# A change to a kernel

A Trainium2 kernel in Tile. Each change is traced through the code before it is run; then its result is given, and at the end why.

## The reference

~~~python
import numpy as np
import jax
import jax.numpy as jnp
def _softmax(x, axis=-1):
    return jax.nn.softmax(x, axis=axis)
def _gelu(x):
    return jax.nn.gelu(x, approximate=True)
def _silu(x):
    return jax.nn.silu(x)
def _sigmoid(x):
    return jax.nn.sigmoid(x)
def _layernorm(x, axis=-1, eps=1e-05):
    m = jnp.mean(x, axis=axis, keepdims=True)
    v = jnp.var(x, axis=axis, keepdims=True)
    return (x - m) / jnp.sqrt(v + eps)
def _scatter_add(tgt, idx, src, axis=0):
    return tgt.at[idx].add(src)
def _segment_sum(src, seg, n):
    return jax.ops.segment_sum(src, seg, n)
kernel_name = 'mk_adaln_ffn_d1_seqx_r2_178a76'
def setup_inputs(seed: int=0):
    np.random.seed(seed)
    _w = jnp.asarray
    def _rec_inputs():
        import jax
        import jax.numpy as jnp
        _rk = jax.random.key(seed)
        x = -0.000125 + 0.9999 * jax.random.normal(jax.random.fold_in(_rk, 1), (2, 2048, 512), jnp.float32)
        _lenS = 2048 - jax.random.randint(jax.random.fold_in(_rk, 7), (2,), 0, max(1, 2048 // 4) + 1, jnp.int32)
        _lenS2 = 2048 - jax.random.randint(jax.random.fold_in(_rk, 8), (2,), 0, max(1, 2048 // 4) + 1, jnp.int32)
        cond_1024 = 0.00513981 + 1.0024 * jax.random.normal(jax.random.fold_in(_rk, 11), (2, 512), jnp.float32)
        return (x, cond_1024)
    x, cond_1024 = _rec_inputs()
    def _L0_cond_setup():
        import jax, jax.numpy as jnp
        import numpy as np
        IN_FEATURES = 512
        OUT_FEATURES = 512
        BATCH = 32
        SEQ = 512
        EPS = 1e-08
        key = jax.random.key(seed)
        k1, k2, k3 = jax.random.split(key, 3)
        Efou = jax.random.normal(k1, (BATCH, SEQ, IN_FEATURES), dtype=jnp.float32)
        y = jax.random.normal(k2, (BATCH, IN_FEATURES), dtype=jnp.float32)
        weight = jax.random.normal(k3, (IN_FEATURES, OUT_FEATURES), dtype=jnp.float32)
        return {'Efou': Efou, 'y': y, 'weight': weight}
    _L0_cond_all = _L0_cond_setup()
    _L0_cond_in = {k: v for k, v in _L0_cond_all.items() if k in ('weight',)}
    del _L0_cond_all
    def _L0_ffn_setup():
        import jax, jax.numpy as jnp
        import numpy as np
        D_MODEL = 512
        HIDDEN = 2048
        N_ROUTING = 2
        key = jax.random.key(seed)
        ks = jax.random.split(key, 10)
        s = 0.02
        x = jax.random.normal(ks[0], (4, 2048, D_MODEL), dtype=jnp.float32)
        gate_w = jax.random.normal(ks[1], (N_ROUTING, D_MODEL), dtype=jnp.float32) * s
        w1 = jax.random.normal(ks[2], (N_ROUTING, D_MODEL, HIDDEN), dtype=jnp.float32) * s
        b1 = jax.random.normal(ks[3], (N_ROUTING, HIDDEN), dtype=jnp.float32) * s
        w2 = jax.random.normal(ks[4], (N_ROUTING, HIDDEN, D_MODEL), dtype=jnp.float32) * s
        b2 = jax.random.normal(ks[5], (N_ROUTING, D_MODEL), dtype=jnp.float32) * s
        sw1 = jax.random.normal(ks[6], (D_MODEL, HIDDEN), dtype=jnp.float32) * s
        sb1 = jax.random.normal(ks[7], (HIDDEN,), dtype=jnp.float32) * s
        sw2 = jax.random.normal(ks[8], (HIDDEN, D_MODEL), dtype=jnp.float32) * s
        sb2 = jax.random.normal(ks[9], (D_MODEL,), dtype=jnp.float32) * s
        return {'x': x, 'gate_w': gate_w, 'w1': w1, 'b1': b1, 'w2': w2, 'b2': b2, 'sw1': sw1, 'sb1': sb1, 'sw2': sw2, 'sb2': sb2}
    _L0_ffn_all = _L0_ffn_setup()
    _L0_ffn_in = {k: v for k, v in _L0_ffn_all.items() if k in ('gate_w', 'w1', 'b1', 'w2', 'b2', 'sw1', 'sb1', 'sw2', 'sb2')}
    del _L0_ffn_all
    return {'x': x, 'cond_1024': cond_1024, 'L0_cond_weight': _L0_cond_in['weight'], 'L0_ffn_gate_w': _L0_ffn_in['gate_w'], 'L0_ffn_w1': _L0_ffn_in['w1'], 'L0_ffn_b1': _L0_ffn_in['b1'], 'L0_ffn_w2': _L0_ffn_in['w2'], 'L0_ffn_b2': _L0_ffn_in['b2'], 'L0_ffn_sw1': _L0_ffn_in['sw1'], 'L0_ffn_sb1': _L0_ffn_in['sb1'], 'L0_ffn_sw2': _L0_ffn_in['sw2'], 'L0_ffn_sb2': _L0_ffn_in['sb2']}
def reference(x, cond_1024, L0_cond_weight, L0_ffn_gate_w, L0_ffn_w1, L0_ffn_b1, L0_ffn_w2, L0_ffn_b2, L0_ffn_sw1, L0_ffn_sb1, L0_ffn_sw2, L0_ffn_sb2):
    import jax
    import jax.numpy as jnp
    def _L0_cond_ref(Efou, y, weight):
        import jax, jax.numpy as jnp
        import numpy as np
        IN_FEATURES = 512
        OUT_FEATURES = 512
        BATCH = 32
        SEQ = 512
        EPS = 1e-08
        scale = 1.0 / np.sqrt(np.float32(weight.shape[0]))
        ys = y * scale
        d = jax.lax.rsqrt(jnp.einsum('bi,io->bo', ys * ys, weight * weight) + EPS)
        out = jnp.einsum('bsi,io->bso', Efou * ys[:, None, :], weight) * d[:, None, :]
        return out
    def _L0_ffn_ref(x, gate_w, w1, b1, w2, b2, sw1, sb1, sw2, sb2):
        import jax, jax.numpy as jnp
        import numpy as np
        D_MODEL = 512
        HIDDEN = 2048
        N_ROUTING = 2
        B, S, D = x.shape
        xf = x.reshape(-1, D)
        gate_scores = xf @ gate_w.T
        gate_probs = jax.nn.softmax(gate_scores, axis=-1)
        top1 = jnp.argmax(gate_probs, axis=-1)
        one_hot = jax.nn.one_hot(top1, N_ROUTING, dtype=xf.dtype)
        masked = xf[None, :, :] * one_hot.T[:, :, None]
        h = jax.nn.relu(jnp.einsum('end,edh->enh', masked, w1) + b1[:, None, :])
        expert_out = jnp.einsum('enh,ehd->end', h, w2) + b2[:, None, :]
        routing_output = expert_out.sum(axis=0)
        shared = jax.nn.relu(xf @ sw1 + sb1) @ sw2 + sb2
        return (routing_output + shared).reshape(B, S, D)
    x = x + _L0_ffn_ref(_L0_cond_ref(x, cond_1024, L0_cond_weight), L0_ffn_gate_w, L0_ffn_w1, L0_ffn_b1, L0_ffn_w2, L0_ffn_b2, L0_ffn_sw1, L0_ffn_sb1, L0_ffn_sw2, L0_ffn_sb2)
    return x
_drawn_inputs = setup_inputs
def setup_inputs(seed=0):
    import zlib
    import numpy as np
    out = dict(_drawn_inputs(seed))
    spreads = {}
    factors = {'L0_ffn_b1': 3.619, 'L0_ffn_sb1': 4.866, 'L0_ffn_sb2': 3.102}
    for name, (base, spread) in spreads.items():
        noise = np.random.default_rng([zlib.crc32(name.encode()), seed]).standard_normal(out[name].shape)
        drawn = base * np.exp(spread * noise) if base else spread * noise
        out[name] = jnp.asarray(drawn.astype(out[name].dtype))
    for name, factor in factors.items():
        out[name] = (out[name] * factor).astype(out[name].dtype)
    return out
~~~

## The kernel

This version passes the check below. Parts that the changes do not touch are left out, as marked.

~~~python
import math
from contextlib import ExitStack
import concourse.bass as bass
import concourse.tile as tile
from concourse import mybir
from concourse.bass import ts
from concourse._compat import with_exitstack
F32 = mybir.dt.float32
I32 = mybir.dt.int32
AF = mybir.ActivationFunctionType
ALU = mybir.AluOpType
@with_exitstack
# ... lines 13 to 27 left out
):
    nc = tc.nc
    P = 128
    D, N = xT.shape
    B = condT.shape[2]
    E = gate.shape[0]
    H = sw1.shape[1]
    assert E == 2
    KD = D // P
    K2 = KD // 2
    T = 512
    NT = N // T
    TPB = NT // B
    NB = N // P
    HC = H // P
    H2 = HC // 2
    GC = 4
    NG = H // (GC * P)
    U = 2 * T
    NU = N // U
    NLARGE = NU - 1
# ... lines 49 to 57 left out
    add, sub = ALU.add, ALU.subtract
    ctx.enter_context(tc.manual_schedule())
    box = {}
    const = ctx.enter_context(tc.tile_pool(name="const", bufs=1))
    wpool = ctx.enter_context(tc.tile_pool(name="wpool", bufs=3))
    work = ctx.enter_context(tc.tile_pool(name="work", bufs=1))
    dram = ctx.enter_context(tc.tile_pool(name="dram", bufs=1, space=bass.MemoryType.DRAM))
    psum = ctx.enter_context(tc.tile_pool(name="psum", bufs=4, space=bass.MemoryType.PSUM))
    def bank(tag, name):
        return psum.tile([P, T], F32, tag=tag, name=name)
    def io(name, shape=None):
        return work.tile(shape or [P, D], F32, tag="io", name=name, bufs=4)
    zs_all = work.tile([P, 7, K2, T], F32, tag="zs", name="zs_all")
    B11, T1, T2, T4, B21, B22, B12 = range(7)
    def zslot(i, W=T):
        return zs_all[:, i].rearrange("p k w -> p (k w)")[:, : K2 * W].rearrange("p (k w) -> p k w", k=K2)
    zD = dram.tile([N + P, D], F32, name="zD")
    zTD = [dram.tile([P, KD, U], F32, name=f"zTD{u}") for u in range(NU)]
# ... lines 76 to 85 stand in the diff
    zeroC = dram.tile([E, P, KD], F32, name="zeroC")
    cond_sb = const.tile([P, KD, B], F32, name="cond_sb")
    nc.sync.dma_start(cond_sb, condT)
    cw_sb = wpool.tile([P, KD, D], F32, tag="w2", name="cw_sb")
    cw_v = cw.rearrange("(k p) o -> p k o", p=P)
    xT_v = xT.rearrange("(k p) n -> p k n", p=P)
    xt = {}
    def load_xT(u):
        xt[u] = work.tile([P, KD, U], F32, tag=f"h{u % 2}", name=f"xt{u}")
        for t in range(2):
            nc.sync.dma_start(xt[u][:, :, ts(t, T)], xT_v[:, :, u * U + t * T : u * U + (t + 1) * T])
# ... lines 97 to 99 left out
    half = K2 * P
# ... lines 101 to 110 left out
    b2_sb = wpool.tile([P, D], F32, tag="w1", name="b2_sb")
    nc.scalar.dma_start(b2_sb[: E + 1, :], b2)
    load_xT(1)
    gate_sb = wpool.tile([P, E, D], F32, tag="w1", name="gate_sb")
    nc.sync.dma_start(gate_sb, gate.unsqueeze(0).to_broadcast([P, E, D]))
    idle = bank("pa", "idle")
    for _ in range(9):
# ... lines 118 to 124 left out
    before = const.tile([P, P], F32, name="before")
# ... lines 126 to 140 left out
    def sums(o, a11, a12, a21, a22):
        s1, s2, s3, s4 = o
        nc.vector.tensor_add(s1, a21, a22)
        nc.vector.tensor_sub(s2, s1, a11)
        nc.vector.tensor_sub(s3, a11, a21)
        nc.vector.tensor_sub(s4, a12, s2)
# ... lines 147 to 152 left out
        for part in parts:
# ... lines 154 to 161 left out
    cwS = {0: wpool.tile([P, 4, K2, K2 * P], F32, tag="w2", name="cwS0")}
    cw2 = wpool.tile([P, KD, D], F32, tag="w2", name="cw2")
    dd = const.tile([P, KD, B], F32, name="dd")
    bsum = const.tile([P, KD], F32, name="bsum")
    def modulation_parts():
# ... lines 167 to 186 left out
        nc.vector.tensor_scalar(nt, nt, -0.5, 1.5, ALU.mult, add)
        nc.vector.tensor_mul(dd, d0, nt)
        yield
        pb = bank("pa", "pb")
        for o in range(KD):
            nc.tensor.matmul(
                pb[:, o : o + 1], b2_sb[: E + 1, ts(o, P)], ones[: E + 1, :1], start=True, stop=True
            )
        nc.vector.tensor_copy(bsum, pb[:, :KD])
# ... lines 196 to 250 stand in the diff
    def zeros_add(e, q, r):
        if q == 0:
            part[e] = work.tile([P, D], F32, tag="zrow", name=f"part{e}", bufs=2)
        for i in range(4):
            s = rb1[:, e, i * H4 + q : i * H4 + q + 1]
            if q == 0 and i == 0:
                nc.vector.tensor_scalar_mul(part[e], r[:, i, :], s)
            else:
                nc.vector.scalar_tensor_tensor(part[e], r[:, i, :], s, part[e], ALU.mult, add)
        if q == H4 - 1:
            zero_late.append(lambda: zeros_end(e))
    def zeros_end(e):
        pc = bank("pa", f"pcr{e}")
        nc.tensor.matmul(pc[:1, :D], ones[:, :1], part[e], start=True, stop=True)
        row = io(f"crow{e}")
        nc.vector.tensor_copy(row[:1, :], pc[:1, :D])
        nc.gpsimd.dma_start(zeroR[1 - e].unsqueeze(0), row[:1, :])
        pc = bank("pa", f"pcc{e}")
        for o in range(KD):
            nc.tensor.matmul(pc[:, o : o + 1], part[e][:, ts(o, P)], ones[:, :1], start=True, stop=True)
# ... lines 271 to 296 stand in the diff
    score = const.tile([P, NB], F32, name="score")
    mask = const.tile([P, NB], F32, name="mask")
    zt = {}
    def rows_of(u, j, tag="pa"):
        pt = bank(tag, f"pt{u}_{j}")
        for k in range(KD):
            nc.tensor.transpose(pt[:, ts(k, P)], zt[u][:, k, ts(j, P)], ident)
        zr = io(f"zr{u}_{j}")
        nc.scalar.copy(zr, pt)
        junk = work.tile([P, D], F32, tag="zp", name=f"junk{u}_{j}")
        c = u * (U // P) + j
        nc.vector.scalar_tensor_tensor(
            junk, zr, 1.0, gdiff, ALU.mult, ALU.mult, accum_out=score[:, c : c + 1],
        )
        nc.gpsimd.dma_start(zD[ts(c, P), :], zr)
    def z_sums(W=T):
        z = [zslot(i, W) for i in range(7)]
        nc.vector.tensor_sub(z[T1], z[B12], z[B11])
# ... lines 315 to 320 stand in the diff
    lo, hi, t0, t1 = slice(0, K2), slice(K2, KD), slice(0, T), slice(T, U)
    def z_unit(u):
        b = u * U // (N // B)
        x_ = xt[u]
        z_ = zt[u] = work.tile([P, KD, U], F32, tag=f"h{2 + u % 2}", name=f"zt{u}")
        rows = list(range(U // P)) if u > 0 else []
        a11, a12, a21, a22 = halves(cws[:, b])
        s1, s2, s3, s4 = (cwS[b][:, i] for i in range(4))
        x11, x12, x21, x22 = x_[:, lo, t0], x_[:, lo, t1], x_[:, hi, t0], x_[:, hi, t1]
        x1, x2, x4 = (
            work.tile([P, K2, T], F32, tag=tag, name=f"x{i}_{u}", bufs=2)
            for i, tag in ((1, "cr"), (2, "cr"), (4, "cs"))
        )
        def product(tag, j, a, x, ps=None):
            start = ps is None
            if rows:
                rows_of(u - 1, rows.pop(0), "po" if j in (6, 7, 4, 3) else "pa")
            if start:
                ps = [bank(tag, f"z{j}_{u}_{i}") for i in range(K2)]
            for k in range(K2):
                for i in range(K2):
                    nc.tensor.matmul(
                        ps[i], a[:, k, ts(i, P)], x[:, k, :],
                        start=(start and k == 0), stop=(k == K2 - 1), skip_group_check=not start,
                    )
            return ps
        def temps(tag):
            return [work.tile([P, T], F32, tag=tag, name=f"z{tag}{u}_{i}", bufs=2) for i in range(K2)]
        def scaled(o, i, k):
            nc.scalar.mul(o, i, dd[:, k, b : b + 1])
        c1, u2, u3 = temps("s1"), temps("u2"), temps("u3")
        p1 = product("po", 1, a11, x11)
# ... lines 353 to 378 left out
        if u == 0:
            p5 = product("po", 5, s1, x1)
            next(modulation)
        p6 = product("pa", 6, s2, x2)
# ... lines 383 to 387 left out
        p7 = product("pa", 7, s3, x12)
# ... lines 389 to 403 left out
            cwS[1] = sums0(1, wpool.tile([P, 4, K2, K2 * P], F32, tag="w2", name="cwS1"))
        p4 = product("pa", 4, a22, x4)
# ... lines 406 to 419 left out
        w = wpool.tile([P, 14, P], F32, tag="w1", name=f"w1m_{c}")
# ... lines 421 to 424 left out
        def make():
            sums([w[:, 6 + 2 * i : 8 + 2 * i] for i in range(4)], w[:, 0:2], w[:, 2:4], a21, w[:, 4:6])
            nc.gpsimd.dma_start(s1S[0, c].rearrange("p s k h -> p (s k) h"), w[:, 6:14])
        return w, make
    first = []
# ... lines 430 to 444 left out
    def small(name, shape=None, dtype=F32):
        return const.tile(shape or [P, 1], dtype, name=name)
    def sort_parts():
# ... lines 448 to 451 left out
        r1 = small("r1", [P, NB])
# ... lines 453 to 499 left out
        def step(acc, r, at, by, name):
            jump = small(name, [P, NB])
            nc.vector.tensor_scalar(jump, r, at, by, ALU.is_ge, ALU.mult)
            nc.vector.tensor_add(acc, acc, jump)
# ... lines 504 to 536 left out
        lo = small("lo", [P, NB])
        nc.vector.tensor_copy(lo, lo_i)
        hi = small("hi", [P, NB])
# ... lines 540 to 571 left out
        yield
    sort = sort_parts()
    late = []
    def begin_late(n):
        for i in range(min(n, len(late))):
            if not isinstance(late[i], list):
                late[i] = [late[i]()]
    def run_late(n, ahead=2):
        begin_late(n)
        for _ in range(min(n, len(late))):
            late.pop(0)[0]()
        begin_late(ahead)
    def unit(name, W, src, bias, row, hooks, after):
# ... lines 585 to 591 stand in the diff
        Q = W // 2
        def quarter(x):
            return x.rearrange("p k w -> p (k w)").rearrange("p (c q) -> p c q", q=Q)
        places = [quarter(zslot(i, W)) for i in range(7)]
        class Operand:
            def __init__(self, x, at):
                left, right = slice(0, Q), slice(Q, W)
                b11, b12, b21, b22 = x[:, :H4, left], x[:, :H4, right], x[:, H4:, left], x[:, H4:, right]
                t1, t2, t4 = (places[i] for i in at[:3])
                t3 = places[at[3]] if len(at) > 3 else b12
                self.of = {"a11": b11, "S1": t1, "S2": t2, "S3": t3, "a22": t4, "a12": b21, "S4": b22}
                self.sums = [
                    lambda: nc.vector.tensor_sub(t1, b12, b11),
                    lambda: nc.vector.tensor_sub(t2, b22, t1),
                    lambda: nc.vector.tensor_sub(t3, b22, b12),
                    lambda: nc.vector.tensor_sub(t4, b21, t2),
# ... lines 608 to 671 stand in the diff
        o11, o12, o21, o22 = o_t[:, lo, t0], o_t[:, lo, t1], o_t[:, hi, t0], o_t[:, hi, t1]
        def at(name):
            for f in hooks.get(name, ()):
                f()
        left, right = slice(0, D // 2), slice(D // 2, D)
        def layer2_once():
            def product(tag, j, wsrc, h, ps=None):
                w = wpool.tile([P, H2, D // 2], F32, tag="w2", name=f"w2{name}_{j}")
                nc.sync.dma_start(w, wsrc)
                start = ps is None
                if start:
                    ps = [half_bank(tag, f"q{j}{name}_{i}") for i in range(K2)]
                for c in range(H2):
                    for i in range(K2):
                        nc.tensor.matmul(
                            ps[i], w[:, c, ts(i, P)], h[:, c, :],
                            start=(start and c == 0), stop=(c == H2 - 1), skip_group_check=not start,
                        )
                return ps
# ... lines 691 to 734 left out
            c1, c2 = (work.tile([P, K2, W], F32, tag="cr", name=f"c{i}{name}", bufs=2) for i in range(2))
# ... lines 736 to 756 left out
                t = wpool.tile([P, 4, H4, P], F32, tag="w2", name=f"w2{name}_{step}_0")
# ... lines 758 to 760 left out
                t = wpool.tile([P, 3 * H4 * P], F32, tag="w2", name=f"w2{name}_{step}_1")
# ... lines 762 to 768 left out
                def product(m, tag=None, ps=None):
                    start = ps is None
                    if start:
                        ps = bank(tag, f"{m}{name}_{step}")[:, :Q]
                    for c in range(H4):
                        nc.tensor.matmul(
                            ps, w[m][:, c, :], x.of[m][:, c, :],
                            start=(start and c == 0), stop=(c == H4 - 1), skip_group_check=not start,
                        )
                    return ps
                def more():
                    nonlocal n
                    n += 1
                    upto = -(-len(fill) * n // 7)
                    for f in fill[len(done) : upto]:
                        f()
                        done.append(f)
                    at(("n", step, n))
                def temp(tag):
                    return work.tile([P, Q], F32, tag=tag, name=f"{tag}{name}_{step}", bufs=2)
# ... lines 789 to 842 left out
        po = [bank("po", f"po{name}_{j}") for j in range(n // P)]
# ... lines 844 to 875 left out
    def hosted(name, zt, load, bias, after):
        W = 2 * P
        po = []
        ws = [load(0, W)]
        def step(c):
# ... lines 881 to 893 left out
            for i in range(2):
                hc = 2 * c + i
# ... lines 896 to 908 left out
        hooks = {("in", c): [lambda c=c: step(c)] for c in range(H2)}
        hooks.update({c: [lambda: box.pop(name)()] for c in range(H2)})
        return hooks
    def shared_after(u):
        def after(j):
# ... lines 914 to 916 left out
            def then(pt):
                nc.vector.tensor_add(xr, pt, xr)
                nc.gpsimd.dma_start(accD[ts(c, P), :], xr)
            return then
        return after
    def stored(a1, d1, name):
        def weights(c):
            w = wpool.tile([P, 14, P], F32, tag="w1", name=f"w1{name}_{c}")
            nc.sync.dma_start(w[:, 0:4, :], a1(c))
            nc.sync.dma_start(w[:, 4:6, :], a1(c + H2)[:, K2:, :])
            nc.sync.dma_start(w[:, 6:14, :], d1(c))
            return w, lambda: None
        return weights
    def shared_weights(u):
        return made if u == 0 else stored(
            shared_a1, lambda c: s1S[0, c].rearrange("p s k h -> p (s k) h"), f"s{u}"
        )
    def shared_src(u, ws):
        return (
            shared_weights(u),
            lambda i: sw2.rearrange("(i c p) d -> i p c d", p=P, i=2)[i],
# ... lines 938 to 943 stand in the diff
    def begin(k):
        ev = nc.values_load(
            box["tab"][:, k : k + 1], engines=(mybir.EngineType.SP,), min_val=0, max_val=E - 1,
            skip_runtime_bounds_check_because="a comparison's result, 0 or 1",
        )
        b1p = work.tile([P, HC], F32, tag="b1p", name=f"b1p{k}", bufs=3)
        nc.sync.dma_start(b1p, b1T[bass.ds(ev, 1), :, :].rearrange("e p c -> p (e c)"))
        if pieces[k][1] >= T:
            zero = work.tile([P, KD], F32, tag="zc", name=f"zc{k}", bufs=2)
            nc.sync.dma_start(zero, zeroC[bass.ds(ev, 1)].rearrange("e p k -> p (e k)"))
        else:
            zero = work.tile([P, D], F32, tag="zrow", name=f"zrow{k}", bufs=2)
# ... lines 956 to 968 left out
    def prepare_unit(k):
        s0, n = pieces[k]
        W = n // 2
        slots = {(0, 0): B11, (1, 0): B21, (1, 1): B22, (0, 1): B12}
        def m0():
            rows = []
            for i in range(2):
                t = work.tile([P, 2, D], F32, tag="cs", name=f"rows{k}_{i}", bufs=2)
                rows += [t[:, 0], t[:, 1]]
            rows += [work.tile([P, D], F32, tag="u3", name=f"row{k}_{i}", bufs=2) for i in range(2)]
            rows += [io(f"zr{k}_{j}") for j in range(2)]
            rows = rows[: n // P]
            for j, r in enumerate(rows):
                gather(r, s0 // P + j)
            box["rows"] = rows
# ... lines 984 to 994 stand in the diff
        def first():
            zt = tile_of()
            rows = [io(f"zr{k}_{j}") for j in range(n // P)]
            for j, r in enumerate(rows):
                gather(r, s0 // P + j)
            box[key] = zt, rows, begin(k)
        def second():
            zt, rows, _ = box[key]
            turn(f"{k}", rows, lambda q: zt[:, q, :n])
        return {at0: [first], at1: [second]}
    def zp_tile():
        return work.tile([P, KD, 2 * P], F32, tag="zp", name="zp")
    def merge(*ds):
        out = {}
        for d in ds:
            for k, v in d.items():
                out.setdefault(k, []).extend(v)
        return out
    def routed_after(k, zero=None):
        def after(j):
            c = pieces[k][0] // P + j
            at = bass.IndirectOffsetOnAxis(ap=box["idx"][:, c : c + 1], axis=0)
            ar = io(f"ar{c}")
            nc.gpsimd.indirect_dma_start(out=ar, out_offset=None, in_=accD[:, :], in_offset=at)
            if zero is not None:
                nc.vector.tensor_add(ar, ar, zero)
            def then(pt):
                nc.vector.tensor_add(ar, pt, ar)
                nc.gpsimd.indirect_dma_start(out=out[:, :], out_offset=at, in_=ar, in_offset=None)
            return then
        return after
    LARGE, HALF, SMALLS = NLARGE, NLARGE + 1, NLARGE + 2
    def sort_step():
# ... lines 1028 to 1056 stand in the diff
                0: [lambda: [rows_of(NU - 1, j) for j in range(4, U // P)]],
            })
        if u < NU - 1:
            hooks = merge(hooks, {
                ("n", 6, 7): [lambda: load_z(u + 1)],
                ("n", 4, 6): [lambda: z_sums()],
            })
        if u + 1 < NU:
            hooks = merge(hooks, first_weights(lambda: shared_weights(u + 1)))
        else:
            hooks = merge(hooks, next_routed(0), next_small(SMALLS))
        unit(f"s{u}", T, shared_src(u, box["ws"]), b1_sb[:, E, :], bsum, hooks, shared_after(u))
    def hosted_small(k):
        zp, _, (ev, b1s, zrow) = box["zp"]
        own = one_of(ev)
        def load(c, W):
            w = wpool.tile([P, KD * W + 2 * D], F32, tag="w2", name=f"ws{k}_{c}")
            nc.sync.dma_start(
                w[:, : KD * W].rearrange("p (k h) -> p k h", k=KD),
                w1[own, :, ts(c, W)].rearrange("e (k p) h -> p (e k) h", p=P),
            )
            nc.sync.dma_start(
                w[:, KD * W :].rearrange("p (c d) -> p c d", c=2),
                w2[own, ts(c, W), :].rearrange("e (c p) d -> p (e c) d", p=P),
            )
            return w
        return hosted(f"r{k}", zp[:, :, :P], load, b1s, routed_after(k, zrow))
    for k in range(NLARGE + 1):
        ev, b1p, zcol = box["b"]
        one = one_of(ev)
        src = (
            routed_weights(k, ev),
            lambda j: w2.rearrange("e (i c p) d -> e i p c d", p=P, i=2)[one, j].rearrange(
                "e p c d -> p (e c) d"
            ),
# ... lines 1092 to 1097 stand in the diff
        else:
            hooks = next_small(HALF, "m1", "m3")
        if k + 1 < NLARGE:
            hooks = merge(hooks, next_small(SMALLS + k + 1))
        unit(f"r{k}", pieces[k][1] // 2, src, b1p, zcol, hooks, routed_after(k))
    s0, n = pieces[HALF]
    zt, _, (ev, b1p, zrow) = box["zp"]
    one = one_of(ev)
    def load(g):
        at = 2 * (g % 3)
        a = zs_all[:, at : at + 2].rearrange("p s k w -> p (s k w)").rearrange("p (k h) -> p k h", k=KD)
        nc.sync.dma_start(a, w1[one, :, ts(g, GC * P)].rearrange("e (k p) h -> p (e k) h", p=P))
        c = wpool.tile([P, GC, D], F32, tag="w2", name=f"w2l_{g}")
        nc.sync.dma_start(c, w2[one, ts(g, GC * P), :].rearrange("e (c p) d -> p (e c) d", p=P))
        return a, c
    piece("l", zt, n, load, b1p, {}, routed_after(HALF, zrow))
    run_late(len(late))
def kernel(x, cond_1024, L0_cond_weight, L0_ffn_gate_w, L0_ffn_w1, L0_ffn_b1,
# ... lines 1116 to 1120 left out
    B, S, D = a["x"].shape
    P = 128
    KD = D // P
    E, H = a["L0_ffn_b1"].shape
# ... lines 1125 to 1143 left out
    for name, v in ins:
        v = np.ascontiguousarray(v)
        arrays[name] = v
        args.append(nc.dram_tensor(name, v.shape, mybir.dt.from_np(v.dtype), kind="ExternalInput").ap())
    args.append(nc.dram_tensor("out", (B * S + P, D), F32, kind="ExternalOutput").ap())
# ... lines 1149 to 1153 left out
~~~

## The check

Each version is built for the chip and then run in the instruction-level simulator with its race detector on. The run must end, and the outputs must be finite and agree with the reference within bounds. A version can fail by a data race, a semaphore race, a deadlock, NaN or inf, wrong values, a read of memory that it has not written, or a refusal by the build. The simulator fills memory that was never written with NaN and refuses most reads of bytes that still belong to an earlier tile. Tile gives a tile its slot at its first write; tiles of one tag take their slots in the order in which the code first writes them, while other ready work may be reordered; a deadlock over slots is found when the kernel is built.

## Change 1, to the kernel above

~~~diff
--- before.py
+++ after.py
@@ -76,10 +76,12 @@
     accD = dram.tile([N + P, D], F32, name="accD")
     s1S = dram.tile([1, H2, P, 4, K2, P], F32, name="s1S")
     s2S = dram.tile([1, 4, P, H2, D // 2], F32, name="s2S")
-    s1E = dram.tile([E, H2, P, 4, K2, P], F32, name="s1E")
     s2E = dram.tile([E, 4, P, H2, D // 2], F32, name="s2E")
     H4 = H2 // 2
     LV = ("A11", "A12", "A22", "S1", "S2", "S3", "S4")
+    s1E = dram.tile([E, H4, P, 4, K2, 2 * P], F32, name="s1E")
+    w1E = dram.tile([E, P, 7, H4 // 2, 2, 7, P], F32, name="w1E")
+    PARTS = ("S2", "S3", "S1", "S4", "a12", "a22", "a11")
     w2S = dram.tile([1, 7, P, 4, H4, P], F32, name="w2S")
     w2E = dram.tile([E, 7, P, 4, H4, P], F32, name="w2E")
     zeroR = dram.tile([E, D], F32, name="zeroR")
@@ -196,55 +198,79 @@
         yield
     modulation = modulation_parts()
     gdiff = work.tile([P, D], F32, tag="zrow", name="gdiff", bufs=2)
-    def job1(e, c):
-        r = work.tile([P, KD, 2, P], F32, tag="cr", name="r1", bufs=2)
-        for i in range(2):
-            nc.gpsimd.dma_start(
-                r[:, :, i, :], w1[e][:, ts(c + i * H2, P)].rearrange("(k p) h -> p k h", p=P)
-            )
-        def make():
-            o = work.tile([P, 4, K2, P], F32, tag="zp", name="o1")
-            lo, hi = slice(0, K2), slice(K2, KD)
-            sums([o[:, i] for i in range(4)], r[:, lo, 0], r[:, hi, 0], r[:, lo, 1], r[:, hi, 1])
-            nc.sync.dma_start(s1E[e, c], o)
-        return make
     def split_twice(todo):
-        def load(src, q, *_):
-            r = wpool.tile([P, 4, D], F32, tag="w2", name="jobr")
-            nc.gpsimd.dma_start(r, src.rearrange("(j k q p) d -> q p (j k) d", p=P, q=H4, k=2)[q])
-            return r
+        steps, held = [], {}
         def group(l0, x, y):
             s2_, s3_, s1_, s4_ = (y[:, l0 : l0 + x(0, 0).shape[1], i] for i in range(4))
             sums((s1_, s2_, s3_, s4_), x(0, 0), x(1, 0), x(0, 1), x(1, 1))
-        def keep(dst, q, l0, n, y):
+        def job(i, load, q, keep_sums, keep, then):
+            def take():
+                if i not in held:
+                    held[i] = wpool.tile([P, 4, D], F32, tag="w2", name="jobr")
+                    load(held[i])
+                return held[i]
+            def first():
+                r = take()
+                S = held["S"] = wpool.tile([P, 4, 2, D // 2], F32, tag="w2", name="jobs")
+                a, b = slice(0, D // 2), slice(D // 2, D)
+                sums([S[:, i] for i in range(4)], r[:, 0:2, a], r[:, 2:4, a], r[:, 0:2, b], r[:, 2:4, b])
+                keep_sums(S)
+            def of_sums(l):
+                S = held["S"]
+                y = work.tile([P, 2, 4, P], F32, tag="cs", name="y", bufs=2)
+                group(0, lambda k, m: S[:, l : l + 2, k, ts(m, P)], y)
+                keep(3 + l, 2, y, lambda k, m: S[:, l : l + 2, k, m * P : D // 2])
+                if l and i + 1 < len(todo):
+                    steps_of[i + 1]()
+            def of_blocks(l0):
+                S, r = held["S"], held[i]
+                y = S.rearrange("p s k d -> p (s k d)")[:, : 12 * P].rearrange("p (l m d) -> p l m d", l=3, m=4)
+                rj = r.rearrange("p (j k) d -> p j k d", k=2)
+                if l0 == 0:
+                    part = lambda k, m, to=D // 2: rj[:, :, k, m * P : to]
+                    n = 2
+                else:
+                    part = lambda k, m, to=D: rj[:, 1:2, k, D // 2 + m * P : to]
+                    n = 1
+                group(l0, lambda k, m: part(k, m, (l0 // 2) * (D // 2) + (m + 1) * P), y)
+                keep(l0, n, y[:, l0 : l0 + n], part)
+            steps_of.append(take)
+            steps.append((4, first))
+            steps.append((2.5, lambda: of_sums(0)))
+            steps.append((2.5, lambda: of_sums(2)))
+            steps.append((2.5, lambda: of_blocks(0)))
+            steps.append((1.5, lambda: of_blocks(2)))
+            if then:
+                steps.append((4, lambda: then(q, held[i])))
+        steps_of = []
+        for i, j in enumerate(todo):
+            job(i, *j)
+        return steps_of[0], steps
+    def job_w1(e, q):
+        def load(r):
+            for c in range(KD):
+                nc.gpsimd.dma_start(
+                    r[:, c].rearrange("p (g h) -> p g h", h=P),
+                    w1[e][ts(c, P), :].rearrange("p (g q h) -> q p g h", g=4, q=H4)[q],
+                )
+        def keep_sums(S):
+            nc.sync.dma_start(s1E[e, q], S)
+        def keep(l0, n, y, x):
+            to = w1E[e, :, l0 : l0 + n, q // 2, q % 2]
+            nc.sync.dma_start(to[:, :, 0:4], y)
+            nc.sync.dma_start(to[:, :, 4:6], x(1, 0).rearrange("p l (m h) -> p l m h", h=P))
+            nc.sync.dma_start(to[:, :, 6], x(0, 0)[:, :, :P])
+        return load, q, keep_sums, keep, None
+    def job_w2(src, q, dst, store, then):
+        def load(r):
+            nc.gpsimd.dma_start(r, src.rearrange("(j k q p) d -> q p (j k) d", p=P, q=H4, k=2)[q])
+        def keep_sums(S):
+            for k in range(2):
+                nc.sync.dma_start(store.rearrange("s p (k q) d -> q k p s d", q=H4)[q, k], S[:, :, k])
+        def keep(l0, n, y, x):
             for i in range(4):
                 nc.sync.dma_start(dst[l0 : l0 + n].rearrange("l p m q d -> q m p l d")[q, i], y[:, :, i])
-        held = load(*todo[0])
-        yield
-        a, b = slice(0, D // 2), slice(D // 2, D)
-        for i, (src, q, dst, store, then) in enumerate(todo):
-            r = held
-            S = wpool.tile([P, 4, 2, D // 2], F32, tag="w2", name="jobs")
-            sums([S[:, i] for i in range(4)], r[:, 0:2, a], r[:, 2:4, a], r[:, 0:2, b], r[:, 2:4, b])
-            for k in range(2):
-                nc.sync.dma_start(store.rearrange("s p (k q) d -> q k p s d", q=H4)[q, k], S[:, :, k])
-            yield
-            for l in (0, 2):
-                y = work.tile([P, 2, 4, P], F32, tag="cs", name="y", bufs=2)
-                group(0, lambda k, m: S[:, l : l + 2, k, ts(m, P)], y)
-                keep(dst, q, 3 + l, 2, y)
-            if i + 1 < len(todo):
-                held = load(*todo[i + 1])
-            yield
-            y = S.rearrange("p s k d -> p (s k d)")[:, : 12 * P].rearrange("p (l m d) -> p l m d", l=3, m=4)
-            rj = r.rearrange("p (j k) d -> p j k d", k=2)
-            group(0, lambda k, m: rj[:, :, k, ts(m, P)], y)
-            group(2, lambda k, m: rj[:, 1:2, k, D // 2 + m * P : D // 2 + (m + 1) * P], y)
-            keep(dst, q, 0, 3, y)
-            if then:
-                yield
-                then(q, r)
-            yield
+        return load, q, keep_sums, keep, then
     part = {}
     rb1 = const.tile([P, E, HC], F32, name="rb1")
     zero_late = []
@@ -271,26 +297,29 @@
         col = const.tile([P, KD], F32, name=f"ccol{e}")
         nc.vector.tensor_copy(col, pc[:, :KD])
         nc.gpsimd.dma_start(zeroC[1 - e], col)
-    class Jobs:
-        def __init__(self, jobs):
-            self.jobs, self.make = jobs, None
-        def step(self, more=True):
-            make, self.make = self.make, (self.jobs.pop(0)() if self.jobs and more else None)
-            if make:
-                make()
-    expert_jobs = Jobs([lambda e=e, c=c: job1(e, c) for e in range(E) for c in range(H2)])
-    split_jobs = [(sw2, q, w2S[0], s2S[0], None) for q in range(H4)]
+    split_jobs = [job_w2(sw2, q, w2S[0], s2S[0], None) for q in range(H4)]
+    split_jobs += [job_w1(e, q) for e in range(E) for q in range(H4)]
     for e in range(E):
         split_jobs += [
-            (w2[e], q, w2E[e], s2E[e], lambda q, r, e=e: zeros_add(e, q, r)) for q in range(H4)
+            job_w2(w2[e], q, w2E[e], s2E[e], lambda q, r, e=e: zeros_add(e, q, r)) for q in range(H4)
         ]
     def split_hooks(n):
-        steps = split_twice([split_jobs.pop(0) for _ in range(n)])
+        begin_first, steps = split_twice([split_jobs.pop(0) for _ in range(n)])
+        total = sum(c for c, _ in steps)
+        slots = 2 * (H2 - 1) - 2
+        state = [0, 0.0]
         def step():
             for f in zero_late[:]:
                 zero_late.remove(f)
                 f()
-            next(steps, None)
+            if state[0] == 0:
+                begin_first()
+            upto = total * state[0] / slots
+            state[0] += 1
+            while steps and state[1] + steps[0][0] / 2 <= upto:
+                cost, f = steps.pop(0)
+                state[1] += cost
+                f()
         hooks = {c: [step] for c in range(H2 - 1)}
         hooks.update({("in", c): [step] for c in range(H2 - 1)})
         return hooks
@@ -315,6 +344,13 @@
         nc.vector.tensor_sub(z[T2], z[B22], z[T1])
         nc.vector.tensor_sub(z[B12], z[B22], z[B12])
         nc.vector.tensor_sub(z[T4], z[B21], z[T2])
+    def quarter_sums(t, x):
+        Q = x.shape[2] // 2
+        b11, b12, b21, b22 = x[:, 0, :Q], x[:, 0, Q:], x[:, 1, :Q], x[:, 1, Q:]
+        nc.vector.tensor_sub(t[:, 0], b12, b11)
+        nc.vector.tensor_sub(t[:, 1], b22, t[:, 0])
+        nc.vector.tensor_sub(t[:, 2], b22, b12)
+        nc.vector.tensor_sub(t[:, 3], b21, t[:, 1])
     def load_z(u):
         for slot, k, t in ((B11, 0, 0), (B21, K2, 0), (B22, K2, T), (B12, 0, T)):
             nc.gpsimd.dma_start(zslot(slot), zTD[u][:, k : k + K2, t : t + T])
@@ -585,7 +621,7 @@
         V = 2 * W
         def half_bank(tag, name):
             return bank(tag, name)[:, :W]
-        weights, a2, d2, ws, split = src
+        weights, a2, d2, first_ws, split, split1 = src
         h11, h22, h21, h12 = (
             work.tile([P, H2, W], F32, tag=f"h{i}", name=f"h{i}{name}") for i in range(4)
         )
@@ -608,64 +644,177 @@
                 ]
         if split is not None:
             x1 = Operand(h11, (0, 1, 2, 3))
-        last = None
-        ws = list(ws) + [weights(c) for c in range(len(ws), 2)]
-        for c in range(H2):
-            if c == 0:
-                ws[0][1]()
-            if c + 1 < H2:
-                ws[c + 1][1]()
-            if len(ws) < min(c + 3, H2):
-                ws.append(weights(c + 2))
-            w = ws[c][0]
-            def product(ps, wi, zi, start, stop, w=w):
-                for k in range(K2):
-                    nc.tensor.matmul(
-                        ps, w[:, wi + k, :], zslot(zi, W)[:, k, :],
-                        start=(start and k == 0), stop=(stop and k == K2 - 1),
-                        skip_group_check=not start,
-                    )
-            def temp(tag):
-                return work.tile([P, W], F32, tag=tag, name=f"{tag}{name}_{c}", bufs=2)
-            def relu(o, i, half, c=c):
-                hc = c + half * H2
-                nc.scalar.activation(o, i, AF.Relu, bias=bias[:, hc : hc + 1], scale=1.0)
-            s1, u2, u3 = temp("s1"), temp("u2"), temp("u3")
-            p1 = half_bank("pa", f"p1{name}_{c}")
-            product(p1, 0, B11, True, True)
-            nc.scalar.copy(s1, p1)
-            if last is not None:
-                last()
-            p6 = half_bank("pa", f"p6{name}_{c}")
-            product(p6, 8, T2, True, True)
-            nc.vector.tensor_add(u2, p6, s1)
-            product(p1, 2, B21, False, True)
-            relu(h11[:, c, :], p1, 0)
-            for f in hooks.get(("in", c), ()):
-                f()
-            p7 = half_bank("pa", f"p7{name}_{c}")
-            product(p7, 10, B12, True, True)
-            nc.vector.tensor_add(u3, p7, u2)
-            p5 = half_bank("po", f"p5{name}_{c}")
-            product(p5, 6, T1, True, True)
-            nc.vector.tensor_add(h22[:, c, :], p5, u3)
-            relu(h22[:, c, :], h22[:, c, :], 1)
-            p4 = half_bank("pa", f"p4{name}_{c}")
-            product(p4, 4, T4, True, True)
-            nc.vector.tensor_add(h21[:, c, :], p4, u3)
-            relu(h21[:, c, :], h21[:, c, :], 1)
-            def last(c=c, p5=p5, u2=u2, product=product, relu=relu):
-                product(p5, 12, B22, False, True)
-                nc.vector.tensor_add(h12[:, c, :], p5, u2)
-                relu(h12[:, c, :], h12[:, c, :], 0)
-            if c > 0:
-                run_late(V // U + 1)
-            for f in hooks.get(c, ()):
-                f()
-        if split is not None:
-            for f in x1.sums:
-                f()
-        last()
+        def layer1_once():
+            last = None
+            ws = list(first_ws) + [weights(c) for c in range(len(first_ws), 2)]
+            for c in range(H2):
+                if c == 0:
+                    ws[0][1]()
+                if c + 1 < H2:
+                    ws[c + 1][1]()
+                if len(ws) < min(c + 3, H2):
+                    ws.append(weights(c + 2))
+                w = ws[c][0]
+                def product(ps, wi, zi, start, stop, w=w):
+                    for k in range(K2):
+                        nc.tensor.matmul(
+                            ps, w[:, wi + k, :], zslot(zi, W)[:, k, :],
+                            start=(start and k == 0), stop=(stop and k == K2 - 1),
+                            skip_group_check=not start,
+                        )
+                def temp(tag):
+                    return work.tile([P, W], F32, tag=tag, name=f"{tag}{name}_{c}", bufs=2)
+                def relu(o, i, half, c=c):
+                    hc = c + half * H2
+                    nc.scalar.activation(o, i, AF.Relu, bias=bias[:, hc : hc + 1], scale=1.0)
+                s1, u2, u3 = temp("s1"), temp("u2"), temp("u3")
+                p1 = half_bank("pa", f"p1{name}_{c}")
+                product(p1, 0, B11, True, True)
+                nc.scalar.copy(s1, p1)
+                if last is not None:
+                    last()
+                p6 = half_bank("pa", f"p6{name}_{c}")
+                product(p6, 8, T2, True, True)
+                nc.vector.tensor_add(u2, p6, s1)
+                product(p1, 2, B21, False, True)
+                relu(h11[:, c, :], p1, 0)
+                for f in hooks.get(("in", c), ()):
+                    f()
+                p7 = half_bank("pa", f"p7{name}_{c}")
+                product(p7, 10, B12, True, True)
+                nc.vector.tensor_add(u3, p7, u2)
+                p5 = half_bank("po", f"p5{name}_{c}")
+                product(p5, 6, T1, True, True)
+                nc.vector.tensor_add(h22[:, c, :], p5, u3)
+                relu(h22[:, c, :], h22[:, c, :], 1)
+                p4 = half_bank("pa", f"p4{name}_{c}")
+                product(p4, 4, T4, True, True)
+                nc.vector.tensor_add(h21[:, c, :], p4, u3)
+                relu(h21[:, c, :], h21[:, c, :], 1)
+                def last(c=c, p5=p5, u2=u2, product=product, relu=relu):
+                    product(p5, 12, B22, False, True)
+                    nc.vector.tensor_add(h12[:, c, :], p5, u2)
+                    relu(h12[:, c, :], h12[:, c, :], 0)
+                if c > 0:
+                    run_late(V // U + 1)
+                for f in hooks.get(c, ()):
+                    f()
+            if split is not None:
+                for f in x1.sums:
+                    f()
+            last()
+        def layer1_twice():
+            plan = [
+                ("A11", B11, h11), ("S2", T2, h12), ("S3", B12, h21), ("S1", T1, h22),
+                ("A12", B21, None), ("A22", T4, None), ("S4", B22, None),
+            ]
+            steps = [(j, g) for j in range(7) for g in range(2)]
+            def load(n):
+                j, g = steps[n]
+                return weights(LV.index(plan[j][0]), g)
+            ws = list(first_ws) + [load(n) for n in range(len(first_ws), 2)]
+            def operand(j, t=None):
+                x = zslot(plan[j][1], W)
+                b11, b12, b21, b22 = x[:, 0, :Q], x[:, 0, Q:], x[:, 1, :Q], x[:, 1, Q:]
+                if t is None:
+                    t = work.tile([P, 4, Q], F32, tag="cr", name=f"t{name}_{j}", bufs=2)
+                    quarter_sums(t, x)
+                t1, t2, t3, t4 = (t[:, i] for i in range(4))
+                return {"a11": b11, "S1": t1, "S2": t2, "S3": t3, "a22": t4, "a12": b21, "S4": b22}
+            def places_of(h, g):
+                return [h[:, m * H4 + 2 * g : m * H4 + 2 * g + 2, :] for m in range(2)]
+            def add(o, x):
+                for a, b in zip(o, x):
+                    nc.vector.tensor_add(a, a, b)
+            def relu(h, half, g):
+                for m in range(2):
+                    for i in range(2):
+                        c = m * H4 + 2 * g + i
+                        hc = c + half * H2
+                        nc.scalar.activation(
+                            h[:, c, :], h[:, c, :], AF.Relu, bias=bias[:, hc : hc + 1], scale=1.0
+                        )
+            beside = [f for c in range(H2) for k in (("in", c), c) for f in [hooks.get(k, ())]]
+            calls = 0
+            def more():
+                nonlocal calls
+                calls += 1
+                upto = len(beside) * calls // (2 * len(steps) - 1)
+                while done[0] < upto:
+                    for f in beside[done[0]]:
+                        f()
+                    done[0] += 1
+            done = [0]
+            of = operand(0, box.pop("t"))
+            for n, (j, g) in enumerate(steps):
+                if len(ws) < min(n + 3, len(steps)):
+                    ws.append(load(n + 2))
+                w = ws[n].rearrange("p (c m) h -> p c m h", c=2)
+                if plan[j][2] is not None:
+                    out = places_of(plan[j][2], g)
+                else:
+                    out = [work.tile([P, 2, W], F32, tag="cs", name=f"c{name}_{n}_{m}", bufs=2) for m in range(2)]
+                o11, o12, o21, o22 = (o[:, :, i * Q : (i + 1) * Q] for o in out for i in range(2))
+                def halves_of(t):
+                    return t.rearrange("p (c q) -> p c q", c=2)
+                def product(m, tag=None, ps=None):
+                    start = ps is None
+                    if start:
+                        ps = bank(tag, f"{m}{name}_{n}")
+                    for i in range(2):
+                        nc.tensor.matmul(
+                            halves_of(ps)[:, i], w[:, i, PARTS.index(m)], of[m],
+                            start=(start and i == 0), stop=True, skip_group_check=True,
+                        )
+                    return ps
+                def temp(tag):
+                    return work.tile([P, W], F32, tag=tag, name=f"{tag}{name}_{n}", bufs=2)
+                s1, u2, u3 = temp("s1"), temp("u2"), temp("u3")
+                p1 = product("a11", "po")
+                nc.scalar.copy(s1, p1)
+                p5 = product("S1", "po")
+                p6 = product("S2", "pa")
+                nc.vector.tensor_add(u2, p6, s1)
+                p7 = product("S3", "pa")
+                nc.vector.tensor_add(u3, p7, u2)
+                nc.vector.tensor_add(o22, halves_of(p5), halves_of(u3))
+                product("a12", ps=p1)
+                nc.scalar.copy(o11, halves_of(p1))
+                more()
+                p4 = product("a22", "pa")
+                nc.vector.tensor_add(o21, halves_of(p4), halves_of(u3))
+                product("S4", ps=p5)
+                nc.vector.tensor_add(o12, halves_of(p5), halves_of(u2))
+                if n > 0:
+                    run_late(1)
+                b11, b12, b21, b22 = (places_of(h, g) for h in (h11, h12, h21, h22))
+                if g == 1 and j < 6:
+                    of = operand(j + 1)
+                if j == 1:
+                    add(b12, b11)
+                elif j == 2:
+                    add(b21, b12)
+                elif j == 3:
+                    add(b12, b22)
+                    add(b22, b21)
+                    relu(h22, 1, g)
+                elif j == 4:
+                    add(b11, out)
+                    relu(h11, 0, g)
+                elif j == 5:
+                    add(b21, out)
+                    relu(h21, 1, g)
+                elif j == 6:
+                    if g == 0:
+                        for f in x1.sums:
+                            f()
+                    add(b12, out)
+                    relu(h12, 0, g)
+                more()
+        if split1:
+            layer1_twice()
+        else:
+            layer1_once()
         run_late(len(late))
         o_t = work.tile([P, KD, V], F32, tag="O", name=f"o{name}")
         lo, hi, t0, t1 = slice(0, K2), slice(K2, KD), slice(0, W), slice(W, V)
@@ -938,6 +1087,7 @@
             lambda s: s2S[0, s],
             ws,
             lambda l: w2S[0, l],
+            False,
         )
     pieces = [(k * U, U) for k in range(NLARGE)] + [(MID, T), (MID2, 2 * P)]
     pieces += [(SMALL + j * P, P) for j in range(NSMALL)]
@@ -984,11 +1134,15 @@
         def half(t):
             rows = box["rows"][t * (W // P) : (t + 1) * (W // P)]
             turn(f"{k}_{t}", rows, lambda q: zslot(slots[q // K2, t], W)[:, q % K2, :])
+        def first_sums():
+            if n == U:
+                box["t"] = work.tile([P, 4, W // 2], F32, tag="cs", name=f"t{k}", bufs=2)
+                quarter_sums(box["t"], zslot(B11, W))
         return {
             "m0": [m0, lambda: box.update(b=begin(k))],
             ("n", 4, 1): [lambda: half(0)],
             ("n", 4, 3): [lambda: half(1)],
-            ("n", 4, 6): [lambda: z_sums(W)],
+            ("n", 4, 6): [first_sums, lambda: z_sums(W)],
         }
     def prepare_rows(k, key, tile_of, at0, at1):
         s0, n = pieces[k]
@@ -1028,29 +1182,36 @@
         next(sort, None)
     def routed_weights(k, ev):
         one = one_of(ev)
+        if k < NLARGE:
+            def weights(l, g):
+                w = wpool.tile([P, 14, P], F32, tag="w1", name=f"w1r{k}_{l}_{g}")
+                nc.sync.dma_start(w, w1E[one, :, l, g].rearrange("e p c m h -> p (e c m) h"))
+                return w
+            return weights
         return stored(
             lambda c: w1[one, :, ts(c, P)].rearrange("e (k p) h -> p (e k) h", p=P),
-            lambda c: s1E[one, c].rearrange("e p s k h -> p (e s k) h"),
+            lambda c: s1E[one, c % H4, :, :, :, ts(c // H4, P)].rearrange("e p s k h -> p (e s k) h"),
             f"r{k}",
         )
     def one_of(ev):
         return bass.ds(ev, 1)
-    def first_weights(get):
+    def first_weights(get, which=((0,), (1,), (2,))):
         def do():
             weights = get()
-            box["ws"] = [weights(c) for c in range(3)]
+            box["ws"] = [weights(*c) for c in which]
         return {"m2": [do]}
     def next_routed(k):
-        return merge(prepare_unit(k), first_weights(lambda: routed_weights(k, box["b"][0])))
+        which = [(LV.index(l), g) for l, g in (("A11", 0), ("A11", 1), ("S2", 0))]
+        return merge(prepare_unit(k), first_weights(
+            lambda: routed_weights(k, box["b"][0]), *([which] if k < NLARGE else [])
+        ))
     def next_small(k, at0=("n", 3, 1), at1=("n", 4, 5)):
         return prepare_rows(k, "zp", zp_tile, at0, at1)
     box["ws"] = [(w, lambda: None) for w, _ in first]
     for u in range(NU):
-        hooks = split_hooks((4, 3, 3, 2)[u])
+        hooks = split_hooks((4, 5, 5, 6)[u])
         if u < 2:
             hooks = merge(hooks, {c: [sort_step] for c in [*range(1, H2 - 1), "m2", "m3", "m4"]})
-        if u > 0:
-            hooks = merge(hooks, {c: [lambda c=c: expert_jobs.step(c < H2 - 2)] for c in range(H2 - 1)})
         if u == 0:
             hooks = merge(hooks, {
                 ("in", 0): [lambda: [rows_of(NU - 1, j) for j in range(4)]],
@@ -1092,6 +1253,7 @@
             lambda s: s2E[one, s].rearrange("e p c d -> p (e c) d"),
             box["ws"],
             (lambda l: w2E[one, l].rearrange("e p m q d -> p (e m) q d")) if k < NLARGE else None,
+            k < NLARGE,
         )
         if k < NLARGE:
             hooks = merge(hosted_small(SMALLS + k), next_routed(k + 1))
~~~

### Trace

1. Hunks in order.
- DRAM: `s1E` becomes `[E,H4,P,4,K2,2P]`; `w1E` `[E,P,7,2,2,7,P]` and the list `PARTS` are new.
- `job1`/`Jobs` go (tags cr, zp). `split_twice` becomes a costed step list over wpool tag w2 (3 slots) and work tag cs (2 slots). `job_w1` and `job_w2` are new.
- `split_hooks` paces the steps over 14 hook calls.
- `quarter_sums` is new.
- `unit` gains `layer1_twice`: tags w1, cr, cs, s1/u2/u3, PSUM pa and po.
- `prepare_unit` adds `box["t"]` (cs). `routed_weights`, `first_weights` and `next_routed` change their indices. Jobs per unit become (4,5,5,6).

2. Constants: D=512, H=2048, KD=4, K2=2, HC=16, H2=8, H4=4, NU=4, NLARGE=3, W=512, Q=256 for large pieces. Jobs: 4 (sw2) + 8 (w1) + 8 (w2) = 20 = 4+5+5+6. So w1 jobs occupy u=1 (five) and u=2 (three), and u=3 holds six w2 jobs. `w1E` and `s1E` are therefore written before unit s3, whose "m2" hook first reads `w1E`.

3. Does `job_w1` place the blocks that the reader expects? `load` gives r[p,c,(g h)] = w1[cP+p, column chunk 4g+q]. Columns a hold chunks q and 4+q; columns b hold 8+q and 12+q. `keep` writes `w1E[e,:,l0:l0+n,q//2,q%2]`, so chunk q=2g+c. The reader's `places_of` takes rows m*H4+2g..+2, the same chunks. `group` lays y out as S2,S3,S1,S4; `x(1,0)` widened to 256 columns gives a12 then a22; `x(0,0)[:,:,:P]` gives a11. That is `PARTS`. Level indices: blocks l=0,1 are A11,A12, l=2 is `rj[:,1:2]` with columns D//2 on (A22), and 3+l are S1..S4, matching `LV`.

4. `s1E` for the mid piece: `keep_sums` stores S [P,4,2,256] at `[e,q]`; the read takes `c % H4` and `ts(c // H4, P)`. For c=5 that is q=1, columns 128..255, chunk 4+1. Correct, and (s k) has strides 512 and 256, which merge.

5. Can the w2 slots deadlock? Code order is r0,S0,r1,S1,r2. r1 is taken inside `of_sums(2)`. S1 and r2 need the slots of r0 and S0: r0's last reader (`of_blocks(2)` or `then`) precedes `first` of job 1 in the list, and S0's last readers are job 0's keeps, issued earlier. `of_blocks` overwrites S flat 0..1023, then 1024..1535; the reads of S by `of_sums` and its DMAs come earlier and are tracked on the same tile. Nothing loops.

6. Do all steps run? Calls have state 0..13 and slots=12. Six w2 jobs cost 6*17=102; at state 11 upto=93.5, while the final `then` needs 100; at state 12 upto=102 and it runs. Call 13 then runs `zero_late`, so `zeros_end(1)` is emitted. The first call begins the load and runs no step, since 2 > 0. For u=0, four w2 jobs without `then` total 52, and all finish by state 12, before layer 2 reads `w2S`.

7. First trip of `layer1_twice`, k=0. `first_ws` holds (0,0),(0,1),(4,0); steps 0,1,2 are A11/0, A11/1, S2/0, which agree. At n=1 `load(3)` takes the slot of ws[0], used at n=0. At n=12, len is already 14. The tile is 14 blocks (c m), split by c=2 and indexed by `PARTS`. `PARTS.index` and `LV.index` both find every name used.

8. PSUM: could the missing start on half 1 add stale data? `start=(start and i == 0)`: the first matmul clears the written-bits of its whole 2 KiB bank, as the Trainium skill's PSUM page states for `first_mm`. The second half therefore overwrites. `product("a12", ps=p1)` then adds on set bits in both halves. `S4` onto p5 is likewise. Each vector add has one PSUM input. Per step two po and three pa banks are needed of four each; the hosted output keeps at least one po bank if it is as its name suggests, leaving enough for p1 and p5. Its lines are left out.

9. Algebra. Inner: u2=p6+p1, u3=p7+u2, o22=p5+u3, o21=p4+u3, o12=p5+S4·b22+u2, o11=p1+a12·b21, the same as the old level. Outer: h12=P6+P1 (j=1), h21=P7+U2 (j=2), then at j=3 h12+=P5 and h22+=U3 with half-1 bias; j=4 finishes h11, j=5 h21, j=6 h12. At j=3, `add(b12,b22)` precedes `add(b22,b21)`, as it must. The bias halves 0,1,1,0 match `layer1_once`.

10. Is a z slot overwritten early by `x1.sums` at j=6? Places 0..3 are B11,T1,T2,T4, last read at j=0,3,1,5; j=6 uses slot 5 (B22) and its cr tile. h11 was finished at j=4 for both g. Safe.

11. cr: t_{j+1} is written after step (j,1)'s products; two slots suffice. Layer 2's c1,c2 follow.

12. cs: `box["t"]` is written at ("n",4,6), before `z_sums`, from B11 filled by `half(0)` at ("n",4,1). It takes a slot freed by the rows tiles and is read through n=1. The c tiles come only at n=8..13, two per step, each consumed by `add(...,out)` in that step. A cs tile in the left-out lines of layer 2 or `hosted` could break this; none is printed. Only n==U sets t, matching `k < NLARGE` at its pop.

13. `more`: 28 calls, 16 entries, 16*27//27=16 and 16*28//27=16, so the index stays in range and all hosted steps run, in order ("in",c), c. Late work: 13 `run_late(1)` calls cover eight row blocks, then `run_late(len(late))` precedes the new `o_t`.

14. Space: r1 and o1 disappear; t, c and y tiles are each 4 KiB, the size cr and cs already had (`x1`, `x4`). No tag grows.

15. Weighing. No printed line gives a fault. The riskiest new access is the half-bank write without start, closed by `start=(start and i == 0)` clearing the whole bank; the next is t in cs, closed by its last read at n=1 before the first c tile at n=8. The remaining risk lies in slot use within the omitted hosted lines. The forecast is that the version passes.

Verdict before the run: it passes the check (chance of passing: 77 in 100).

### Result

The version passed the check.

## Why change 1 passed

A near version produced NaN or inf:

~~~text
NonfiniteError: zeroC_86 has 512 nan elements, 100%
~~~

From that version to this one:

~~~diff
--- before.py
+++ after.py
@@ -307,5 +307,5 @@
         begin_first, steps = split_twice([split_jobs.pop(0) for _ in range(n)])
         total = sum(c for c, _ in steps)
-        slots = 2 * (H2 - 1) - 1
+        slots = 2 * (H2 - 1) - 2
         state = [0, 0.0]
         def step():
~~~

The easiest place to break is the last deferred call. `zeros_add` for the final job of expert 1 only appends `zeros_end` to `zero_late`; the list is drained at the top of a later `step()`. So the job's `then` must run before the last hook call.

The hooks give 14 calls, states 0 to 13. With `split_hooks((4, 5, 5, 6)[u])`, unit 3 holds six w2 jobs of cost 17, total 102. Before the final `then` the spent cost is 98, and it needs `upto` of at least 98 + 4/2 = 100. With `slots = 2 * (H2 - 1) - 2` = 12, state 12 gives 102, so `then` runs, and the call at state 13 drains `zero_late` first.

The near version had 13: state 12 gives about 94.2, `then` runs at state 13 after that call's drain, and no printed line drains the list later. `nc.gpsimd.dma_start(zeroC[1 - e], col)` is never issued for e = 1, so `zeroC[0]` stays unwritten. One expert's entry is 128 × 4 = 512 elements, which matches "512 nan elements, 100%"; the message does not say which entry, likely 0. The rule comes from the code, with the checker filling unwritten memory with NaN.

On a chip. No chip run of this version is shown, and a pass in the simulator leaves that open.

The trace in hindsight. The forecast was right. Step 6 decided it: it found that the final `then` needs 100, that state 11 gives 93.5 and state 12 gives 102, and that call 13 emits `zeros_end(1)`. The near version's message confirms that drain as the fragile point, though step 15 ranked other accesses as riskier.

Step 8 on the hosted output's bank ("as its name suggests") and step 12 on tag cs rested on left-out lines; the pass settles both, since a deadlock over slots is found when the kernel is built. Step 6's claim that all steps run is settled too.

To carry over. When paced steps queue work that only a later hook call drains, work out at which call the last queuing step runs, and check that at least one draining call comes after it.
